# A change to a kernel

A Trainium2 kernel in Tile for eight cores. Each change is traced through the code before it is run; then its result is given, and at the end why.

## The inputs

From the reference program:

~~~python
kernel_name = 'mk_recurrent_d2_jaxref_r4_41cfc6'
~~~

The reference program's inputs, by name, type and shape, before any split over the cores:

~~~text
L0_attn_x: bfloat16 [4, 1024, 256]
L0_attn_qkv_w: bfloat16 [256, 768]
L0_attn_qkv_b: bfloat16 [768]
L0_attn_proj_w: bfloat16 [256, 256]
L0_attn_proj_b: bfloat16 [256]
L0_attn_rel_bias: bfloat16 [127, 16]
L0_ffn_w_router: bfloat16 [256, 32]
L0_ffn_w_gate: bfloat16 [32, 256, 256]
L0_ffn_w_up: bfloat16 [32, 256, 256]
L0_ffn_w_down: bfloat16 [32, 256, 256]
L1_attn_Wq: bfloat16 [256, 256]
L1_attn_bq: bfloat16 [256]
L1_attn_Wk: bfloat16 [256, 256]
L1_attn_bk: bfloat16 [256]
L1_attn_Wv: bfloat16 [256, 256]
L1_attn_bv: bfloat16 [256]
L1_ffn_Wg: bfloat16 [256, 8]
L1_ffn_bg: bfloat16 [8]
L1_ffn_W1: bfloat16 [8, 256, 1024]
L1_ffn_b1: bfloat16 [8, 1024]
L1_ffn_W2: bfloat16 [8, 1024, 256]
L1_ffn_b2: bfloat16 [8, 256]
~~~

## The kernel

This version passes the check below. Parts that the changes do not touch are left out, as marked.

~~~python
from contextlib import ExitStack
import numpy as np
import ml_dtypes
import concourse.bass as bass
import concourse.tile as tile
from concourse import mybir
F32 = mybir.dt.float32
BF = mybir.dt.bfloat16
U32 = mybir.dt.uint32
AF = mybir.ActivationFunctionType
OP = mybir.AluOpType
AX = mybir.AxisListType
GROUPS = [list(range(8))]
NB = 129
def input_shard_spec():
    ax = ("core_a", "core_b", "hbm")
    return {
        "L0_attn_x": (("core_a", "core_b"), "hbm", None),
        "L0_ffn_w_gate": (ax, None, None),
        "L0_ffn_w_up": (ax, None, None),
        "L0_ffn_w_down": (ax, None, None),
    }
def _consts():
    bf = ml_dtypes.bfloat16
    p = np.arange(128)
    ident = np.eye(128)
    ustrict = (p[:, None] < p[None, :]).astype(np.float64)
    uincl = (p[:, None] <= p[None, :]).astype(np.float64)
    nlow = -(p[:, None] >= p[None, :]).astype(np.float64)
    ones = np.ones((128, 128))
    seg = np.tile((np.arange(128) % 32 != 0)[None, :], (128, 1))
    iorow = np.repeat(np.arange(192)[None, :], 128, 0)
    ca = np.concatenate([ident, ones, iorow], 1).astype(bf)
    seg8 = np.tile((np.arange(64) % 8 != 0)[None, :], (128, 1))
    cb = np.concatenate([ustrict, uincl, nlow, seg, seg8], 1).astype(bf)
    bins = np.array(list(range(1, 128)) + [0, 128])
    e = np.arange(256)
    ang = 2 * np.pi * np.outer(e, bins) / 256
    Fr, Fi = np.cos(ang), -np.sin(ang)
    Fi[:, 127:] = 0
    Fm = np.concatenate([Fr, Fi], 1)
    fwd = Fm.reshape(2, 128, 258).transpose(1, 0, 2)
    wgt = np.where((bins == 0) | (bins == 128), 1.0, 2.0) / 256
    Ir = (np.cos(ang) * wgt).T
    Ii = (-np.sin(ang) * wgt).T[:127]
    inv = np.concatenate([Ir, Ii], 0).reshape(2, 128, 256).transpose(1, 0, 2)
    cf = np.concatenate([fwd.reshape(128, -1), inv.reshape(128, -1)], 1).astype(bf)
    ex = np.arange(32)
    core, e4 = ex // 4, ex % 4
    iota32 = np.tile(1.0 * ex, (128, 1))
    B1 = np.tile(1024.0 * e4 + 128 * core, (128, 1))
    B2 = np.tile(4096.0 + 32 * e4 - 128 - 1024 * e4, (128, 1))
    coef = np.tile(128.0 - 32 * np.arange(4), (128, 1))
    col = np.tile(np.arange(32.0), (128, 1))
    pp = p[:, None].astype(np.float64)
    mh = np.tile(np.array([-0.5] * 4 + [0.5, -1.0, 0, 0]), (128, 1))
    hmask = np.zeros((128, 8))
    for h in range(8):
        hmask[16 * h : 16 * h + 16, h] = 1
    cval = np.tile((np.arange(8) // 2)[None, :], (128, 1))
    cs = np.concatenate([iota32, B1, B2, coef, col, pp, mh, hmask, cval, pp + 1], 1).astype(np.float32)
    pc = np.zeros((8, 128, 24), np.float32)
    for r in range(8):
        pc[r, :, 0:4] = 4 * r + np.arange(4)
        pc[r, :, 4:12] = np.arange(8) < r
        pc[r, :, 12:20] = (np.arange(8) == r - 1) * (r % 2)
    hsel = np.zeros((16, 16, 64))
    for h in range(16):
        hsel[h, h] = 1
    hsel = hsel.reshape(16, 1024).astype(bf)
    return ca, cb, cf, cs, pc, hsel
class _InOrder:
    def __init__(self, tc, engine):
        self._tc, self._engine = tc, engine
    def __getattr__(self, name):
        fn = getattr(self._engine, name)
        return lambda *a, **k: self._tc.keep_in_program_order(fn(*a, **k))
def kernel(tc, ins, outs):
    nc = tc.nc
    V, S, G, PE = (_InOrder(tc, e) for e in (nc.vector, nc.scalar, nc.gpsimd, nc.tensor))
    SP = nc.sync
    out = outs[0]
    ca_np, cb_np, cf_np, cs_np, pc_np, hsel_np = _consts()
    ca_d = nc.inline_tensor(ca_np, name="ca")
    cb_d = nc.inline_tensor(cb_np, name="cb")
    cf_d = nc.inline_tensor(cf_np, name="cf")
    cs_d = nc.inline_tensor(cs_np, name="cs")
    pc_d = nc.inline_tensor(pc_np, name="pc")
    it_d = nc.inline_tensor(np.repeat(np.arange(1, 513, dtype=np.int16)[None, :], 128, 0), name="it512")
    x2_d = nc.dram_tensor("x2_d", [4, 128, 256], BF)
    hsel_d = nc.inline_tensor(hsel_np, name="hsel")
    y_all = nc.dram_tensor("y_all", [5, 8, 128, 256], BF)
    x_all = nc.dram_tensor("x_all", [128, 8, 1024], BF)
    with (
        tc.sbuf_pool(name="sb", bufs=1) as sb,
        tc.sbuf_pool(name="wk", bufs=2) as wk,
        tc.psum_pool(name="pg", bufs=4) as pg,
        ExitStack() as l0ps,
    ):
        pb = l0ps.enter_context(tc.psum_pool(name="pb", bufs=2))
        def T(name, shape, dt=F32, tag=None):
            return sb.tile(shape, dt, name=name, tag=tag or name)
        def P1(shape=(128, 512), dt=F32):
            return pg.tile(list(shape), dt, name="pg1", tag="pg1")
        def P2(shape=(128, 1024), dt=F32):
            return pb.tile(list(shape), dt, name="pb1", tag="pb1")
        def AG(dst, src, pattern, stream, sizes=None):
            with tc.collective(replica_groups=GROUPS, shared_outs=[dst], sems=1, stream=stream) as cc:
                (recv,) = cc.sems
                inc = cc.remote_dma_broadcast_einops(dst, src, remote_sem=recv, repeat=pattern)
                cc.wait_inc(recv, inc, acquire=[dst])
        x_sb = T("x_sb", [128, 4, 256], BF)
        wr = T("wr", [128, 2, 32], BF)
        ca = T("ca", [128, 448], BF)
        cb = T("cb", [128, 576], BF)
        cs = T("cs", [128, cs_np.shape[1]])
        pc = T("pc", [128, 24])
        xin = ins["L0_attn_x"][:, :, :].rearrange("b (c p) d -> p (b c) d", p=128)
        SP.dma_start(out=x_sb[:], in_=xin)
        nc.scalar.dma_start(out=ca[:], in_=ca_d[:, :])
        SP.dma_start(out=wr[:], in_=ins["L0_ffn_w_router"][:, :].rearrange("(k p) e -> p k e", p=128))
        nc.scalar.dma_start(out=cs[:], in_=cs_d[:, :])
        wqkv = T("wqkv", [128, 2, 768], BF)
        nc.scalar.dma_start(out=wqkv[:], in_=ins["L0_attn_qkv_w"][:, :].rearrange("(k p) e -> p k e", p=128))
        bq6 = T("bq6", [6, 128], BF)
        pid = SP.partition_id()
        SP.dma_start(out=pc[:], in_=pc_d[bass.ds(pid, 1), :, :].rearrange("o p k -> p (o k)"))
        SP.dma_start(out=cb[:], in_=cb_d[:, :])
        SP.dma_start(out=bq6[:], in_=ins["L0_attn_qkv_b"][:].rearrange("(m p) -> m p", p=128))
        relT = T("relT", [64, 64, 16], BF)
        rb = ins["L0_attn_rel_bias"][:, :]
        SP.dma_start(out=relT[:].rearrange("q j h -> q (j h)"), in_=bass.AP(rb.tensor, rb.offset, [[16, 64], [1, 1024]]))
        hsel = T("hsel", [16, 1024], BF)
        SP.dma_start(out=hsel[:], in_=hsel_d[:, :])
        def hold(inst, after, why):
            tc.add_manual_dep(
                inst.ins, after.ins.name, mybir.DependencyInfo(mybir.DependencyClass.Sync, mybir.DependencyReason.DATA), reason=why
            )
        wg = T("wg", [128, 4, 2, 256], BF)
        wu = T("wu", [128, 4, 2, 256], BF)
        wd = T("wd", [128, 4, 2, 256], BF)
        wp = T("wp", [128, 2, 256], BF)
        bp = T("bp", [1, 256], BF)
        cf = T("cf", [128, cf_np.shape[1]], BF)
        fwd = cf[:, 0:516].rearrange("p (k n) -> p k n", k=2)
        inv = cf[:, 516:1028].rearrange("p (k n) -> p k n", k=2)
        whr = T("whr", [128, 3, 2, 256], BF)
        bhr = T("bhr", [3, 256], BF)
        wg1 = T("wg1", [128, 2, 8], BF)
        bg1 = T("bg1", [1, 8], BF)
        b1r = T("b1r", [64, 128], BF)
        b2r = T("b2r", [8, 256], BF)
        it512 = T("it512", [128, 512], mybir.dt.int16)
        W1 = T("W1", [128, 8, 2, 1024], BF)
        W2 = T("W2", [128, 8, 8, 256], BF)
        def load_l0(after, which):
            for t, n in which:
                if n in ("gate", "up", "down"):
                    i = SP.dma_start(out=t[:].rearrange("p e k f -> p (e k) f"), in_=ins["L0_ffn_w_" + n][:, :, :].rearrange("e (k p) f -> p (e k) f", p=128))
                elif n == "w":
                    i = SP.dma_start(out=t[:], in_=ins["L0_attn_proj_w"][:, :].rearrange("(k p) e -> p k e", p=128))
                else:
                    i = SP.dma_start(out=t[:], in_=ins["L0_attn_proj_b"][:].unsqueeze(0))
                hold(i, after, "behind the routing exchange")
        def load_one(chain, o, i):
            d = SP.dma_start(out=o, in_=i)
            hold(d, chain[-2], "two loads in flight")
            chain.append(d)
        def load_l1(after):
            chain = [after, after]
            ld = lambda o, i: load_one(chain, o, i)
            ld(cf[:], cf_d[:, :])
            for i, n in enumerate("qkv"):
                ld(whr[:, i], ins["L1_attn_W" + n][:, :].rearrange("(k p) d -> p k d", p=128))
                ld(bhr[i : i + 1, :], ins["L1_attn_b" + n][:].unsqueeze(0))
            ld(wg1[:], ins["L1_ffn_Wg"][:, :].rearrange("(k p) e -> p k e", p=128))
            ld(bg1[:], ins["L1_ffn_bg"][:].unsqueeze(0))
            ld(b1r[:], ins["L1_ffn_b1"][:, :].rearrange("e (t p) -> (e t) p", p=128))
            ld(b2r[:], ins["L1_ffn_b2"][:, :])
            ld(it512[:], it_d[:, :])
            load_w(chain[-1], (0,))
        def load_w(after, es):
            chain = [after, after]
            ld = lambda o, i: load_one(chain, o, i)
            for e in es:
                ld(W1[:, e], ins["L1_ffn_W1"][e].rearrange("(k p) f -> p k f", p=128))
                ld(W2[:, e], ins["L1_ffn_W2"][e].rearrange("(t p) d -> p t d", p=128))
        ident, ones, iorow, io192 = ca[:, 0:128], ca[:, 128:256], ca[:, 256:384], ca[:, 256:448]
        ustr, uinc, nlow, seg = (cb[:, 128 * i : 128 * i + 128] for i in range(4))
        iota32, B1, B2 = cs[:, 0:32], cs[:, 32:64], cs[:, 64:96]
        coef, colv, pv = cs[:, 96:100], cs[:, 100:132], cs[:, 132:133]
        mh, hmask = cs[:, 133:141], cs[:, 141:149]
        cval, p1v, seg8 = cs[:, 149:157], cs[:, 157:158], cb[:, 512:576]
        myexp, prior, carsel = pc[:, 0:4], pc[:, 4:12], pc[:, 12:20]
        mm, tp = PE.matmul, PE.transpose
        vB = T("vB", [128, 8, 8, 2, 17], BF)
        G.memset(vB[:], 0.0)
        for h2 in range(2):
            G.memset(vB[64 * h2 : 64 * h2 + 64, :, :, h2, 16], 1.0)
        exc = T("exc", [128, 5, 32], BF)
        G.memset(exc[:, 0, :], 0.0)
        bias = T("bias", [64, 16, 64], BF)
        G.tensor_copy(out=bias[:], in_=relT[:, ::-1, :].rearrange("q j h -> q h j"))
        i2 = T("i2", [64, 2, 64], BF)
        for w in range(2):
            G.tensor_copy(out=i2[:, w, :], in_=ident[0:64, 0:64])
        def transpose_all(src, nm, tag=None):
            dst = T(nm, [128, 2, 512], BF, tag=tag)
            for k in range(2):
                pt = P1((128, 1024), BF)
                for c in range(4):
                    tp(out=pt[:, c * 128 : c * 128 + 128], in_=src[:, c, k * 128 : k * 128 + 128], identity=ident)
                (S.copy if k else V.tensor_copy)(out=dst[:, k, :], in_=pt[:, 0:512])
            return dst
        junk = T("junk", [128, 512], BF)
        V.memset(junk[:], 0.0)
# ... lines 217 to 219 left out
        def spin(n):
            jt = P1()
            for _ in range(n):
                mm(jt[:], junk[:, 0:128], junk[:], start=True, stop=True)
        spin(3)
        S.activation(out=warm[:], in_=one512[:, 0:1], func=AF.Sqrt)
# ... lines 226 to 246 left out
        def fill_iox(q):
            S.copy(out=iox[:, :, 8 * q : 8 * q + 8], in_=iorow.unsqueeze(2).to_broadcast([128, 128, 8]))
# ... lines 249 to 269 left out
        spin(3)
        with tc.collective(replica_groups=GROUPS, shared_outs=[ev[:]], sems=1, stream="idx") as cc:
            (recv,) = cc.sems
            inc = cc.remote_dma_broadcast_einops(ev[:], pay[:], remote_sem=recv, repeat="R p f -> S p R f")
            S.activation(out=rs1[:], in_=rs1[:], func=AF.Sqrt)
            fill_iox(1)
# ... lines 276 to 287 left out
            for c in range(4):
                G.tensor_tensor(out=exc[:, c + 1, :], in0=exc[:, c, :], in1=oh[:, c, :], op=OP.add)
            cc.wait_inc(recv, inc, acquire=[ev[:]])
        with tc.collective(replica_groups=GROUPS, shared_outs=[x_all[:, :, :]], sems=1, stream="xall") as cc:
            (recv,) = cc.sems
            inc = cc.remote_dma_broadcast_einops(x_all[:, :, :], xn[:].rearrange("p c d -> p (c d)"), remote_sem=recv, repeat="R p f -> S p R f")
            bcol = T("bcol", [128, 6])
            pt = P1((128, 1024), BF)
# ... lines 296 to 305 left out
            def qk(m, o):
                pp_ = P1()
                cc_ = slice(o + m * 128, o + m * 128 + 128)
                for k in range(2):
                    mm(pp_[:], wqkv[:, k, cc_], xnT[:, k, :], start=(k == 0), stop=(k == 1))
                if o == 0:
                    S.activation(out=qT[:, m, :], in_=pp_[:], func=AF.Identity, scale=0.25, bias=bcol[:, m : m + 1])
                else:
                    S.activation(out=kT[:, m, :], in_=pp_[:], func=AF.Identity, bias=bcol[:, 2 + m : 3 + m])
            def kmask(engine, m, hs):
                ks = kT[:, m, :].rearrange("p (w k) -> p w k", w=8)
                for h in hs:
                    if engine is S:
                        S.activation(out=kM[:, m, :, h, :], in_=ks, func=AF.Copy, scale=hmask[:, h : h + 1])
                    else:
                        engine.tensor_scalar(kM[:, m, :, h, :], ks, hmask[:, h : h + 1], None, OP.mult)
# ... lines 322 to 324 left out
            MB = T("MB", [128, 2, 4, 32], BF)
            M = T("M", E3, BF)
# ... lines 327 to 346 left out
            RH = T("RH", [128, 2, 2, 4, 32], BF)
# ... lines 348 to 393 left out
            S.activation(out=warm[:], in_=one512[:, 0:1], func=AF.Exp)
            cc.wait_inc(recv, inc, acquire=[x_all[:, :, :]])
        xg = T("xg", [128, 5, 256], BF)
        xrows = x_all[:, :, :].rearrange("p r (c d) -> (p r c) d", c=4)
        gats = []
        for t in (4, 0, 1, 2, 3):
            gat = G.indirect_dma_start(
                out=xg[:, t, :], out_offset=None, in_=xrows, in_offset=bass.IndirectOffsetOnAxis(ap=idx[:, t : t + 1], axis=0)
            )
            gats.append(gat)
        load_l0(gats[0], ((wd, "down"), (wp, "w"), (bp, "b")))
        ecnt = T("ecnt", [128, 8, 32])
# ... lines 406 to 408 left out
        def v_proj(wq):
            pp_ = P1()
            for w in range(4):
                ww = 4 * wq + w
                for h2 in range(2):
                    o_ = pp_[64 * h2 : 64 * h2 + 64, w * 128 : w * 128 + 128]
                    for k in range(2):
                        mm(o_, xnT[:, k, 64 * ww : 64 * ww + 64], wv4[:, k, h2], start=(k == 0), stop=(k == 1))
            for h2 in range(2):
                ps = slice(64 * h2, 64 * h2 + 64)
                S.copy(out=vB[ps, 4 * wq : 4 * wq + 4, :, h2, 0:16], in_=pp_[ps, :].rearrange("p (w a d) -> p w a d", w=4, a=8))
# ... lines 420 to 424 left out
        def a_scores(pr):
# ... lines 426 to 439 left out
            smx = wk.tile([128, 16], BF, name="smx", tag="smx")
# ... lines 441 to 443 left out
        def a_max(pr):
            sp, smx = at[pr]["sp"], at[pr]["smx"]
            ptm = P1((128, 1024), BF)
            tp(out=ptm[0:16, 0:128], in_=smx[:], identity=ident)
            mT = wk.tile([16, 128], BF, name="mT", tag="mT")
            V.tensor_copy(out=mT[:], in_=ptm[0:16, 0:128])
            at[pr]["mT"] = mT
        def a_exp(pr):
            sp, mT = at[pr]["sp"], at[pr]["mT"]
            for m in range(2):
                mm(sp[:, 512 * m : 512 * m + 512], mT[:], hsel[:, 512 * m : 512 * m + 512], start=False, stop=True, skip_group_check=True)
            pe_ = wk.tile([128, 1024], BF, name="pe_", tag="pe_")
            S.activation(out=pe_[:], in_=sp[:], func=AF.Exp)
            at[pr]["pe"] = pe_
        def a_tr(pr):
            pe_ = at[pr]["pe"]
            pt = P1((128, 1024), BF)
            for hp in range(8):
                tp(out=pt[:, hp * 128 : hp * 128 + 128], in_=pe_[:, hp * 128 : hp * 128 + 128], identity=ident)
            pT = wk.tile([128, 1024], BF, name="pT", tag="pT")
            V.tensor_copy(out=pT[:], in_=pt[:])
            at[pr]["pT"] = pT
        def a_av(pr):
# ... lines 467 to 479 left out
            rc = wk.tile([128, 16], F32, name="rc", tag="rc")
# ... lines 481 to 487 left out
        def a_aoT(pr):
            pt2 = P1((128, 1024), BF)
            for k in range(2):
                tp(out=pt2[:, k * 128 : k * 128 + 128], in_=aob[:, pr, k * 128 : k * 128 + 128], identity=ident)
            S.copy(out=aoT[:, :, pr * 128 : pr * 128 + 128], in_=pt2[:, 0:256].rearrange("p (k n) -> p k n", k=2))
        def a_out(pr):
            pp_ = P1()
            for k in range(2):
                mm(pp_[:, 0:256], aoT[:, k, pr * 128 : pr * 128 + 128], wp[:, k, :], start=(k == 0), stop=False)
            mm(pp_[:, 0:256], one512[:, 0:128], bpp[:], start=False, stop=True)
            S.mul(out=sO[:, pr, :], in_=pp_[:, 0:256], mul=0.5)
        WF = T("WF", [128, 3, 2, 258], BF)
        bF = T("bF", [1, 3, 258], BF)
        bhT = T("bhT", [128, 2, 3], BF)
        def wfreq(i):
            for m in range(2):
                pp_ = P1()
                for k in range(2):
                    mm(pp_[:, 0:258], whr[:, i, k, m * 128 : m * 128 + 128], fwd[:, k, :], start=(k == 0), stop=(k == 1))
                S.copy(out=WF[:, i, m, :], in_=pp_[:, 0:258])
            pp_ = P1()
            for k in range(2):
                mm(pp_[0:1, 0:258], bhT[:, k, i : i + 1], fwd[:, k, :], start=(k == 0), stop=(k == 1))
            S.copy(out=bF[:, i, :], in_=pp_[0:1, 0:258])
# ... lines 512 to 514 left out
        def x_tr(t):
            pt = P1((128, 1024), BF)
            for k in range(2):
                tp(out=pt[:, k * 128 : k * 128 + 128], in_=xg[:, t, k * 128 : k * 128 + 128], identity=ident)
            if t == 4:
                V.tensor_copy(out=xgT[:, :, :, 128:160], in_=pt[:, 0:256].rearrange("p (k e n) -> p k e n", k=2, e=4))
            else:
                V.tensor_copy(out=xgT[:, :, t, 0:128], in_=pt[:, 0:256].rearrange("p (k n) -> p k n", k=2))
        def f_up(e):
            for f in range(2):
                gu2 = P1()
                gp, up = gu2[:, 0:160], gu2[:, 160:320]
                for w, pp_ in ((wg, gp), (wu, up)):
                    for k in range(2):
                        mm(pp_, w[:, e, k, f * 128 : f * 128 + 128], xgT[:, k, e, :], start=(k == 0), stop=(k == 1))
                th = wk.tile([128, 160], F32, name="th", tag="th")
                S.activation(out=th[:], in_=gp, func=AF.Tanh, scale=0.5)
                gu = wk.tile([128, 160], F32, name="gu", tag="gu")
                V.scalar_tensor_tensor(out=gu[:], in0=th[:], scalar=1.0, in1=gp, op0=OP.add, op1=OP.mult)
                V.scalar_tensor_tensor(out=hx[:, e, f, :], in0=gu[:], scalar=0.5, in1=up, op0=OP.mult, op1=OP.mult)
        def f_down(e):
            yp = P1()
            for f in range(2):
                mm(yp[:, 0:256], hx[:, e, f, 0:128], wd[:, e, f, :], start=(f == 0), stop=(f == 1))
            S.copy(out=y_sb[:, e, :], in_=yp[:, 0:256])
# ... lines 540 to 602 left out
        ydst = [y_all[t, :, :, :] for t in range(5)]
        with tc.collective(replica_groups=GROUPS, shared_outs=ydst, sems=1, stream="y") as cc:
            (recv,) = cc.sems
            inc = 0
            for t in range(5):
                inc += cc.remote_dma_broadcast_einops(ydst[t], y_sb[:, t, :], remote_sem=recv, repeat="R p f -> S R p f")
            a_scores(3)
            a_av(0)
# ... lines 611 to 638 left out
            a_out(3)
            cc.wait_inc(recv, inc, acquire=ydst)
        yt = T("yt", [128, 4, 256], BF, tag="relT")
        yrows = y_all[:, :, :, :].rearrange("t r p d -> (t r p) d")
# ... lines 643 to 653 left out
        def x2_a(c):
            r = wk.tile([128, 256], F32, name="r", tag="r")
            V.scalar_tensor_tensor(out=r[:], in0=yt[:, c, :], scalar=ge[:, c : c + 1], in1=xn[:, c, :], op0=OP.mult, op1=OP.add)
            th2 = wk.tile([128, 256], F32, name="th2", tag="th2")
            S.activation(out=th2[:], in_=r[:], func=AF.Tanh, scale=0.5)
            rr[c] = (r, th2)
# ... lines 660 to 674 left out
        def x2_c(c):
            cc_ = slice(c, c + 1)
            V.tensor_scalar(xn2[:, c, :], x2[:, c, :], mv2[:, cc_, 0], rs2[:, cc_], OP.subtract, OP.mult)
            pt = P1((128, 1024), BF)
            for k in range(2):
                tp(out=pt[:, k * 128 : k * 128 + 128], in_=xn2[:, c, k * 128 : k * 128 + 128], identity=ident)
            S.copy(out=x2T[:, :, c * 128 : c * 128 + 128], in_=pt[:, 0:256].rearrange("p (k n) -> p k n", k=2))
# ... lines 682 to 689 left out
        x2_c(1)
        xrow = [SP.dma_start(out=x2_d[0:2, :, :].rearrange("c p d -> p c d"), in_=xn2[:, 0:2, :])]
        x2_b((2, 3))
        wfreq(1)
        x2_c(2)
        x2_c(3)
        xrow.append(SP.dma_start(out=x2_d[2:4, :, :].rearrange("c p d -> p c d"), in_=xn2[:, 2:4, :]))
        wfreq(2)
        glp = P1()
# ... lines 699 to 703 left out
        l0ps.close()
        pa = l0ps.enter_context(tc.psum_pool(name="pa", bufs=1))
        B48 = [128, 4, 8]
        l1 = T("l1", B48)
# ... lines 708 to 716 left out
        S.activation(out=pe1[:], in_=pe1[:], func=AF.Exp)
# ... lines 718 to 751 left out
        def cmul(dst, a, b, conj):
            ta = wk.tile([128, 2, NB], F32, name="ta", tag="th")
            tb = wk.tile([128, 2, NB], F32, name="tb", tag="gu")
            V.tensor_tensor(out=ta[:], in0=a, in1=b, op=OP.mult)
            V.tensor_tensor(out=tb[:, 0, :], in0=a[:, 0, :], in1=b[:, 1, :], op=OP.mult)
            V.tensor_tensor(out=tb[:, 1, :], in0=a[:, 1, :], in1=b[:, 0, :], op=OP.mult)
            V.tensor_tensor(out=dst[:, 0, :], in0=ta[:, 0, :], in1=ta[:, 1, :], op=OP.add if conj else OP.subtract)
            V.tensor_tensor(out=dst[:, 1, :], in0=tb[:, 1, :], in1=tb[:, 0, :], op=OP.subtract if conj else OP.add)
        xk2 = lambda c: xk[:, c].rearrange("p a n -> p (a n)")
        def freq(c, i):
            pp_ = P1()
            for k in range(2):
                mm(pp_[:, 0:258], x2T[:, k, c * 128 : c * 128 + 128], WF[:, i, k, :], start=(k == 0), stop=False)
            mm(pp_[:, 0:258], one512[:, 0:128], bF[:, i, :], start=False, stop=True)
            S.copy(out=f[:, c, i].rearrange("p a n -> p (a n)"), in_=pp_[:, 0:258])
        def power(c):
            sq = wk.tile([128, 3, 2, NB], F32, name="sq", tag="pe_")
            V.tensor_tensor(out=sq[:], in0=f[:, c], in1=f[:, c], op=OP.mult)
            V.tensor_tensor(out=mag[:, c], in0=sq[:, :, 0, :], in1=sq[:, :, 1, :], op=OP.add)
            cmul(raw[:, c], f[:, c, 1], f[:, c, 2], False)
        def units():
            mflat = mag[:].rearrange("p c b n -> p c (b n)")
            S.activation(out=mflat, in_=mflat, func=AF.Sqrt)
            V.tensor_scalar(mflat, mflat, 1e-8, None, OP.add)
            V.tensor_tensor(out=mag[:, :, 1, :], in0=mag[:, :, 1, :], in1=mag[:, :, 2, :], op=OP.mult)
            V.reciprocal(out=mag[:, :, 1, :], in_=mag[:, :, 1, :])
            for c in range(4):
                V.tensor_tensor(out=xk[:, c], in0=raw[:, c], in1=mag[:, c, 1, :].unsqueeze(1).to_broadcast([128, 2, NB]), op=OP.mult)
        def units_q():
            for c in range(4):
                V.reciprocal(out=mag[:, c, 0, :], in_=mag[:, c, 0, :])
# ... lines 783 to 806 left out
        def unbind_a(c):
# ... lines 808 to 814 left out
            o_ = wk.tile([128, 2, NB], BF, name="o_", tag="o_")
            oc = wk.tile([128, 2, NB], F32, name="oc", tag="r")
# ... lines 817 to 819 left out
        def unbind_b(c):
            of = ob[c][:].rearrange("p a n -> p (a n)")
            pt2 = P1((128, 1024), BF)
            for k in range(2):
                tp(out=pt2[:, k * 128 : k * 128 + 128], in_=of[:, k * 128 : k * 128 + 128], identity=ident)
            oT = wk.tile([128, 2, 128], BF, name="oT", tag="oT")
            V.tensor_copy(out=oT[:], in_=pt2[:, 0:256].rearrange("p (k n) -> p k n", k=2))
            ob[c] = oT
        def unbind_c(c):
            oT = ob[c]
            pp_ = P1()
            for k in range(2):
                mm(pp_[:, 0:256], oT[:, k, :], inv[:, k, :], start=(k == 0), stop=(k == 1))
            V.tensor_scalar(s1[:, c, :], pp_[:, 0:256], 0.5, None, OP.mult)
# ... lines 834 to 853 left out
        RJ = lambda j: RH2[:].rearrange("p q e j -> p (q e) j")[:, :, j]
# ... lines 855 to 864 left out
        for h in range(2):
            ps = slice(64 * h, 64 * h + 64)
            ev_ = lambda q: sl[ps, 1, q].rearrange("p (b t) -> p b t", t=2)[:, :, h]
            V.scalar_tensor_tensor(out=tv[ps, 8:12], in0=ev_(0), scalar=128.0, in1=ev_(1), op0=OP.mult, op1=OP.add)
        ix2 = T("ix2", [128, 12], U32)
        V.tensor_scalar(ix2[:], tv[:], -1.0, 0.0, OP.add, OP.max)
        xg2 = T("xg2", [128, 12, 256], BF, tag="iox")
        order = []
        for b in range(4):
            order += [2 * b, 8 + b, 2 * b + 1]
        x2rows = x2_d[:, :, :].rearrange("c p d -> (c p) d")
        for t in order:
            gi = G.indirect_dma_start(
                out=xg2[:, t, :], out_offset=None, in_=x2rows, in_offset=bass.IndirectOffsetOnAxis(ap=ix2[:, t : t + 1], axis=0)
            )
            for x_ in xrow:
                hold(gi, x_, "rows written")
        V.tensor_tensor(out=ws[:, 0:8], in0=sl[:, 0, 2], in1=sl[:, 0, 3], op=OP.add)
        for h in range(2):
            ps = slice(64 * h, 64 * h + 64)
            ev_ = lambda q: sl[ps, 1, q].rearrange("p (b t) -> p b t", t=2)[:, :, h]
            V.tensor_tensor(out=ws[ps, 8:12], in0=ev_(2), in1=ev_(3), op=OP.add)
        PTt = [T("PT0", [128, 4, 512], BF, tag="wu")] + [T("PT%d" % i, [128, 2, 512], BF, tag=g) for i, g in enumerate(("xg", "xgT", "hx", "y_sb"), 1)]
        PT = [PTt[0][:, i] for i in range(4)] + [PTt[1 + i // 2][:, i % 2] for i in range(8)]
        PT = {t: PT[n] for n, t in enumerate(order)}
        def place(t):
            V.tensor_scalar(PT[t], it512[:], tv[:, t : t + 1], None, OP.is_equal)
        freq(1, 2)
        for i in range(3):
            freq(2, i)
        cw = T("cw", B48)
        ok = [T("ok0", B48), T("ok1", B48)]
        for k in range(2):
            V.tensor_tensor(
                out=ok[k][:],
                in0=iota32[:, 0:8].unsqueeze(1).to_broadcast(B48),
                in1=if2[:, :, k : k + 1].to_broadcast(B48),
                op=OP.is_equal,
            )
            V.tensor_tensor(out=ok[k][:], in0=ok[k][:], in1=w12[:, :, k : k + 1].to_broadcast(B48), op=OP.mult)
        V.tensor_tensor(out=cw[:], in0=ok[0][:], in1=ok[1][:], op=OP.add)
        lostk = lost[:].rearrange("p (c k) -> p c k", c=4)
        cwo = T("cwo", B48)
        for k in range(2):
            V.tensor_tensor(out=ok[k][:], in0=ok[k][:], in1=lostk[:, :, k : k + 1].to_broadcast(B48), op=OP.mult)
        V.tensor_tensor(out=cwo[:], in0=ok[0][:], in1=ok[1][:], op=OP.add)
        lsum = T("lsum", [128, 1], BF)
        V.tensor_reduce(out=lsum[:], in_=lost[:], axis=AX.X, op=OP.max)
        nlp = P1()
        mm(nlp[0:1, 0:1], lsum[:], ones[:, 0:1], start=True, stop=True)
        nlost = T("nlost", [1, 1], mybir.dt.int32)
        V.tensor_copy(out=nlost[:], in_=nlp[0:1, 0:1])
        cwb = T("cwb", B48, BF)
        V.tensor_copy(out=cwb[:], in_=cw[:])
        cwT = T("cwT", [8, 512], BF)
        pt = P1((128, 1024), BF)
        for c in range(4):
            tp(out=pt[0:8, c * 128 : c * 128 + 128], in_=cwb[:, c, :], identity=ident)
        S.copy(out=cwT[:], in_=pt[0:8, 0:512])
        acc = pa.tile([128, 1024], F32, name="acc", tag="acc")
        for b in range(2):
            mm(acc[:, 512 * b : 512 * b + 512], junk[:, 0:128], junk[:], start=True, stop=False)
        ac = lambda c: acc[:, 256 * c : 256 * c + 256]
        for c in range(4):
            mm(ac(c), cwT[:, c * 128 : c * 128 + 128], b2r[:], start=False, stop=False)
        x2g = T("x2g", [128, 2, 8, 192], BF, tag="OHs")
        hTs, yb = {}, {}
        def g_tr(t):
            pt = P1((128, 1024), BF)
            for k in range(2):
                tp(out=pt[:, k * 128 : k * 128 + 128], in_=xg2[:, t, k * 128 : k * 128 + 128], identity=ident)
            if t < 8:
                V.tensor_copy(out=x2g[:, :, t, 0:128], in_=pt[:, 0:256].rearrange("p (k n) -> p k n", k=2))
            else:
                e = 2 * (t - 8)
                V.tensor_copy(out=x2g[:, :, e : e + 2, 128:192], in_=pt[:, 0:256].rearrange("p (k e n) -> p k e n", k=2, e=2))
        def up(e):
            hTs[e] = T("hT", [128, 8, 192], BF, tag=("wqkv", "whr")[e % 2])
            for q in range(4):
                pp_ = P1()
                for f2 in range(2):
                    ft = 2 * q + f2
                    for k in range(2):
                        mm(pp_[:, 192 * f2 : 192 * f2 + 192], W1[:, e, k, ft * 128 : ft * 128 + 128], x2g[:, k, e, :], start=(k == 0), stop=(k == 1))
                for f2 in range(2):
                    ft = 2 * q + f2
                    S.activation(out=hTs[e][:, ft, :], in_=pp_[:, 192 * f2 : 192 * f2 + 192], func=AF.Gelu_apprx_tanh, bias=b1T[:, e * 8 + ft : e * 8 + ft + 1])
        def evac(t, yp):
            y_ = wk.tile([128, 256], BF, name="y2", tag="y2")
            S.activation(out=y_[:], in_=yp, func=AF.Copy, scale=ws[:, t : t + 1])
            yb[t] = y_
        def down(e):
            yA = py.tile([128, 256], F32, name="yA", tag="yA")
            for ft in range(8):
                mm(yA[:], hTs[e][:, ft, 0:128], W2[:, e, ft, :], start=(ft == 0), stop=(ft == 7))
            evac(e, yA[:])
            if e % 2 == 0:
                yb["B"] = py.tile([128, 256], F32, name="yB", tag="yB")
            h = e % 2
            for ft in range(8):
                mm(yb["B"][64 * h : 64 * h + 64, :], hTs[e][:, ft, 128:192], W2[:, e, ft, :], start=(ft == 0), stop=(ft == 7))
            if h:
                evac(8 + e // 2, yb["B"][:])
        def combine(t, last=False):
            for c in range(4):
                mm(ac(c), PT[t][:, c * 128 : c * 128 + 128], yb[t][:], start=False, stop=False)
        def overflow():
            ET = mybir.EngineType
            n = nc.values_load(nlost[0:1, 0:1], engines=(ET.PE, ET.DVE, ET.Activation), min_val=0, max_val=128)
            with tc.If(n > 0):
                for e in range(8):
                    for c in range(4):
                        hy = T("hO", [128, 10, 128], BF, tag="iox")
                        hO, y_ = hy[:, 0:8], hy[:, 8:10].rearrange("p a n -> p (a n)")
                        for q in range(2):
                            pp_ = P1()
                            for f4 in range(4):
                                for k in range(2):
                                    ft = 4 * q + f4
                                    nc.tensor.matmul(pp_[:, 128 * f4 : 128 * f4 + 128], W1[:, e, k, ft * 128 : ft * 128 + 128], x2T[:, k, c * 128 : c * 128 + 128], start=(k == 0), stop=(k == 1))
                            for f4 in range(4):
                                ft = 4 * q + f4
                                nc.scalar.activation(out=hO[:, ft, :], in_=pp_[:, 128 * f4 : 128 * f4 + 128], func=AF.Gelu_apprx_tanh, bias=b1T[:, e * 8 + ft : e * 8 + ft + 1])
                        yo = P1()
                        for ft in range(8):
                            nc.tensor.matmul(yo[:, 0:256], hO[:, ft, :], W2[:, e, ft, :], start=(ft == 0), stop=(ft == 7))
                        nc.vector.tensor_scalar(y_, yo[:, 0:256], cwo[:, c, e : e + 1], None, OP.mult)
                        nc.tensor.matmul(ac(c), ident, y_, start=False, stop=False)
        py = l0ps.enter_context(tc.psum_pool(name="py", bufs=1))
        power(0)
        for t in order[0:3]:
            g_tr(t)
        power(1)
        for e in range(8):
            up(e)
            if e == 0:
                for i in range(3):
                    freq(3, i)
                for t in order[3:5]:
                    g_tr(t)
                for t in order[0:3]:
                    place(t)
                power(2)
            elif 2 * e + 1 < 8 or e < 7:
                nxt = e + 2
                if nxt < 8:
                    for t in ((nxt, 8 + nxt // 2) if nxt % 2 == 0 else (nxt,)):
                        g_tr(t)
                if e + 1 < 8:
                    for t in ((e + 1, 8 + (e + 1) // 2) if (e + 1) % 2 == 0 else (e + 1,)):
                        if t not in order[0:3]:
                            place(t)
            if e == 1:
                power(3)
            if e == 2:
                units()
            if e > 0:
                down(e - 1)
            if e > 1:
                combine(e - 2)
                if e % 2 and e > 2:
                    combine(8 + (e - 3) // 2)
            if e == 3:
                carry()
                units_q()
            if e == 4:
                unbind_a(0)
            if e == 5:
                unbind_a(1)
                unbind_b(0)
            if e == 6:
                unbind_a(2)
                unbind_b(1)
                unbind_c(0)
                unbind_a(3)
            if e == 7:
                unbind_b(2)
                unbind_c(1)
                overflow()
        unbind_b(3)
        unbind_c(2)
        down(7)
        combine(6)
        unbind_c(3)
        combine(7)
        combine(11)
        for b in range(2):
            mm(acc[:, 512 * b : 512 * b + 512], junk[:, 0:128], junk[:], start=False, stop=True)
        fin = T("fin", [128, 4, 256], BF, tag="xT")
        for c in range(4):
            th3 = wk.tile([128, 256], F32, name="th2", tag="th2")
            S.activation(out=th3[:], in_=ac(c), func=AF.Tanh, scale=0.5)
            r = wk.tile([128, 256], F32, name="r3", tag="r")
            V.scalar_tensor_tensor(out=r[:], in0=th3[:], scalar=1.0, in1=ac(c), op0=OP.add, op1=OP.mult)
            V.tensor_tensor(out=r[:], in0=r[:], in1=s1[:, c, :], op=OP.mult)
            V.tensor_tensor(out=fin[:, c, :], in0=r[:], in1=x2[:, c, :], op=OP.add)
        oall = T("oall", [128, 4, 8, 256], BF, tag="kM")
        o4 = out[:, :, :].rearrange("b s d -> (b s) d").rearrange("(r c p) d -> c p r d", r=8, p=128)
        odst = [oall[:, c] for c in range(4)]
        with tc.collective(replica_groups=GROUPS, shared_outs=odst, sems=4, stream="out") as cc:
            incs = []
            for c in range(4):
                incs.append(cc.remote_dma_broadcast_einops(odst[c], fin[:, c, :], remote_sem=cc.sems[c], repeat="R p f -> S p R f"))
            for c in range(4):
                cc.wait_inc(cc.sems[c], incs[c], acquire=[odst[c]])
        for c in range(4):
            SP.dma_start(out=o4[c], in_=oall[:, c])
~~~

## The check

Each version is built for the chip and then run in the instruction-level simulator with its race detector on. The run must end, and the outputs must be finite and agree with the reference within bounds. A version can fail by a data race, a semaphore race, a deadlock, NaN or inf, wrong values, a read of memory that it has not written, or a refusal by the build. The simulator fills memory that was never written with NaN and refuses most reads of bytes that still belong to an earlier tile. Tile gives a tile its slot at its first write; tiles of one tag take their slots in the order in which the code first writes them, while other ready work may be reordered; a deadlock over slots is found when the kernel is built.

## Change 1, to the kernel above

~~~diff
--- before.py
+++ after.py
@@ -4,6 +4,7 @@
 import concourse.bass as bass
 import concourse.tile as tile
 from concourse import mybir
+from concourse.replica_groups import get_dma_mask_from_physical, logical_to_physical_core_id
 F32 = mybir.dt.float32
 BF = mybir.dt.bfloat16
 U32 = mybir.dt.uint32
@@ -1062,10 +1063,25 @@
         o4 = out[:, :, :].rearrange("b s d -> (b s) d").rearrange("(r c p) d -> c p r d", r=8, p=128)
         odst = [oall[:, c] for c in range(4)]
         with tc.collective(replica_groups=GROUPS, shared_outs=odst, sems=4, stream="out") as cc:
-            incs = []
+            POOL = [mybir.EngineType.Pool]
+            def rank0(arm):
+                return logical_to_physical_core_id(arm.logical - arm.logical % 8, arm.node_id_4)
+            def mask(arm, r):
+                mine = logical_to_physical_core_id(arm.logical - arm.logical % 8 + r, arm.node_id_4)
+                return get_dma_mask_from_physical(mine, rank0(arm))
             for c in range(4):
-                incs.append(cc.remote_dma_broadcast_einops(odst[c], fin[:, c, :], remote_sem=cc.sems[c], repeat="R p f -> S p R f"))
+                for arm in tc.SwitchCoreId(POOL):
+                    r = arm.logical % 8
+                    cc.remote_dma(
+                        oall[:, c, r, :],
+                        fin[:, c, :],
+                        remote_sem=cc.sems[c],
+                        pid=rank0(arm) % 8,
+                        routing_id=arm.pa.rid,
+                        dma_engine_mask=mask(arm, r),
+                    )
             for c in range(4):
-                cc.wait_inc(cc.sems[c], incs[c], acquire=[odst[c]])
-        for c in range(4):
-            SP.dma_start(out=o4[c], in_=oall[:, c])
+                for arm in tc.SwitchCoreId(POOL + [mybir.EngineType.SP]):
+                    if arm.logical % 8 == 0:
+                        cc.wait_inc(cc.sems[c], sum(mask(arm, r).bit_count() for r in range(8)), acquire=[odst[c]])
+                        SP.dma_start(out=o4[c], in_=oall[:, c])
~~~

### Trace

1. The diff, in order.
 - Import hunk: adds `get_dma_mask_from_physical` and `logical_to_physical_core_id`.
 - Helper hunk: `POOL`, `rank0(arm)` and `mask(arm, r)`. These are build-time Python and touch no memory.
 - Send hunk: four `remote_dma_broadcast_einops` calls become four `tc.SwitchCoreId(POOL)` blocks. Each arm has one `cc.remote_dma` from `fin[:, c, :]` into `oall[:, c, r, :]`, raising `cc.sems[c]` on rank 0.
 - Receive hunk: `wait_inc` moves into a switch over Pool and SP, taken only where `arm.logical % 8 == 0`. Its count becomes a sum of bit counts.
 - Store hunk: `SP.dma_start(out=o4[c], ...)` moves inside the `with` and inside that arm.

2. Names. `mybir` is already imported, and both new functions are imported at the top. `r` in the arm loop is an int 0..7. In the earlier final loop `r` named a work tile, but its last use, the `fin` add, comes before the collective. `mask` and `rank0` read only their arguments. `POOL + [mybir.EngineType.SP]` is a list plus a list. Nothing is unbound.

3. Shapes. `oall` is [128, 4, 8, 256] BF, so `oall[:, c, r, :]` is [128, 256]. `fin[:, c, :]` is also [128, 256] BF. The old pattern `"R p f -> S p R f"` put source rank R at index R of the `odst[c]` axis of size 8, and the new explicit `r` is that same index. For c=0, r=0 the bytes in each partition are 0..511. For c=1, r=3 they start at (8+3)*512 = 5632. For c=3, r=7 they are 15872..16383, the end of the 16 KiB row. The eight writers of one c are disjoint and fill [128, 8, 256] exactly.

4. Is the DMA legal? Source and destination are both SBUF and both BF, with partitions in dim 0 and a contiguous last dim of 512 bytes. There is no cast, no transpose and no PSUM. The Trainium skill's DMA page bars PSUM and off-dim-0 partition steps, and neither occurs here.

5. Source readiness. `fin[:, c, :]` is written on the Vector queue by `V.tensor_tensor(out=fin[:, c, :], ...)`. The sends name `fin[:, c, :]` as an input and are traced after it, so the read-after-write edge crosses to the Pool engine of the switch. `fin` reuses tag `xT` and is not overwritten afterwards, so a send that finishes late meets no new writer of its source.

6. Do remote writes reach `oall` while rank 0 still uses the previous holder of tag `kM`? `oall` is a new tile on `kM` with bufs=1. The collective still declares `shared_outs=odst`, all four slices, before any send, as the passing kernel did. Entry to the collective still carries the local release of that slot and the handshake with peers. The new sends stay inside the `with` and name a sub-slice of a declared output. Only rank 0 is written now, a subset of the destinations declared earlier.

7. Which core is targeted? `rank0(arm)` maps logical id minus logical%8. For logical 0..7 that is the physical id of logical 0, and `% 8` gives its index on the chip. `routing_id=arm.pa.rid` is the sender's own, and all eight ranks of `GROUPS` share one chip. Rank 0's own arm sends to itself, so slot r=0 is filled by the same path and no local copy is missing.

8. Semaphore count, the point most open to a hang. The receiver waits for `sum(mask(arm, r).bit_count() for r in range(8))`. On rank 0's arm, `mask(arm, r)` is built from physical(0+r) and physical(0). On sender r's arm, `mask(arm, r)` is built from physical(logical - logical%8 + r), its own id, and the same rank 0. The two are identical for every r, so the wait sums exactly the masks the senders use. The skill's DMA page says each participating engine's last descriptor posts +1. If the mask names the engines used, r=0 adds popcount(mask0), r=3 adds popcount(mask3), r=7 adds popcount(mask7), and the total equals the wait. The source's slowest dim is 128 partitions, which every divisor up to 16 that is a power of two divides. Whether a mask of odd width is spread over all its engines is not stated by the skill. The printed code uses the same function on both sides.

9. Can different increments meet one wait? There are four sems, one per c, and each c has one send per rank. The threshold is the full total, so the wait on `cc.sems[c]` cannot pass before all eight have landed. The skill warns about two DMAs in flight sharing a semaphore when an intermediate threshold is used. Waiting for the full total avoids that.

10. Cores 1..7 no longer wait. No send raises their `cc.sems`, since every send targets rank 0, so no arrival is left unconsumed there. They never read `oall`. There is no cyclic wait either: senders wait on entry only, and rank 0 waits on senders.

11. The store on rank 0. `SP.dma_start(out=o4[c], in_=oall[:, c])` follows `wait_inc(..., acquire=[odst[c]])` in the same arm, and both Pool and SP are in the switch. Acquiring `odst[c]` orders the read of `oall[:, c]` after the wait. `o4[c]` is [128, 8, 256], which matches.

12. Removed: the stores of `out` on cores 1..7. Is `out` on those cores compared? If each core's copy were checked, it would hold unwritten NaN. The printed code shows eight cores each writing the full `out` and no output sharding. The code does not settle which copy is read. This is the main residual doubt.

13. Space: no tile is added. The hidden lines (`a_av`, `a_scores`, `carry`, `unbind_a`, `x2_b`) lie before this tail, and the diff does not touch them.

14. Weighing. No printed line produces a race, a short count or an illegal operand. The riskiest new access is rank 0's read of `oall[:, c]`, closed by `cc.wait_inc(cc.sems[c], sum(...), acquire=[odst[c]])` with matching masks. What remains is whether the other cores' outputs are compared, which would give NaN, and whether the builder accepts a wait under a switch. The forecast leans to a pass.

Verdict before the run: it passes the check (chance of passing: 62 in 100).

### Result

The version passed the check.

## Why change 1 passed

A near version read memory that it had not written, or went out of bounds:

~~~text
concourse.bass_interp.WorkerFailure: Worker process crashed during simulation: 3 (exit code 1), 4 (exit code 1), 8 (exit code 1)
Worker 3 raised RuntimeError: Attempt to read data for sbuf tensor oall_3233 (id: 289) accessed memory that's potentially conflicting with
- hr__1085 (line 103, id: 162)
(The other workers' errors are in this exception's `raised`, and on stderr.)
~~~

From that version to this one:

~~~diff
--- before.py
+++ after.py
@@ -1082,7 +1082,6 @@
                     )
             for c in range(4):
-                for arm in tc.SwitchCoreId(POOL):
+                for arm in tc.SwitchCoreId(POOL + [mybir.EngineType.SP]):
                     if arm.logical % 8 == 0:
                         cc.wait_inc(cc.sems[c], sum(mask(arm, r).bit_count() for r in range(8)), acquire=[odst[c]])
-        for c in range(4):
-            SP.dma_start(out=o4[c], in_=oall[:, c])
+                        SP.dma_start(out=o4[c], in_=oall[:, c])
~~~

The riskiest place is the read of `oall[:, c]`, a tile on the recycled tag `kM`. After the change every `cc.remote_dma` lands on rank 0 of the group, so on the other seven cores nothing writes `oall`.

In this version `SP.dma_start(out=o4[c], in_=oall[:, c])` sits under `if arm.logical % 8 == 0`, beside the `cc.wait_inc` that acquires `odst[c]`. Only the core that receives the data reads it. `wait_inc` itself holds no engine; it is the later read of an acquired buffer that waits for the count, and here that read is in the same arm. The switch includes SP because the store issues there.

The near version left the store after the collective, on every core. Its run stopped with "Attempt to read data for sbuf tensor oall_3233" in bytes "potentially conflicting with" `hr__1085`. Workers 3, 4 and 8 crashed; the text is worker 3's, and likely the others failed alike. On the seven cores other than rank 0 `oall` had never been filled, so the bytes still counted as an earlier tile's; the check states that such a read is refused. The missing wait on those cores does not hold the store back: a read after the join waits for the largest total over the arms, and the join pads the arms that announced less up to it. In the kernel before the change the broadcast filled `oall` on all eight cores, which protected the unconditional store.

The count holds too: sender and waiter evaluate the same `mask(arm, r)` expression, and each `cc.sems[c]` is awaited at its full total.

The trace in hindsight. Step 11 decided it: the wait and the store share rank 0's arm, with SP in the switch. Step 10 adds that the other cores "never read `oall`", the point the near version broke.

Step 12's "The printed code shows eight cores each writing the full `out`" is true of the kernel before the change; after it only the rank 0 arm stores. Its doubt, whether other cores' copies are compared, is settled for this check by the pass, as is step 14's doubt about a wait under a switch.

Step 8 left open how a mask's engines are used; the pass shows these counts were met in the simulator. Step 7's "all eight ranks of `GROUPS` share one chip" is an assumption the printed lines do not state.

To carry over. When a broadcast to all cores is narrowed to one receiver, check that every read of the received tile is limited to that core and stands where the acquired count covers it.
